# A change to a kernel

A Trainium2 kernel in raw Bass. Each change is traced through the code before it is run; then its result is given, and at the end why.

## The inputs

The reference program's inputs, by name, type and shape:

~~~text
x: float32 [50000, 128]
src: int32 [50000]
dst: int32 [50000]
edge_type_32: int32 [50000]
L0_gnn_Wl: float32 [128, 128]
L0_gnn_Wr: float32 [128, 128]
L0_gnn_att: float32 [4, 32]
L0_gnn_bias_conv: float32 [128]
L0_gnn_gn_weight: float32 [128]
L0_gnn_gn_bias: float32 [128]
L0_gnn_gn_mean_scale: float32 [128]
L1_gnn_basis: float32 [2, 4, 128, 128]
L1_gnn_comp: float32 [2, 32, 4]
L1_gnn_loop_w: float32 [2, 128, 128]
L1_gnn_bias: float32 [2, 128]
~~~

## The kernel

This version passes the check below. Parts that the changes do not touch are left out, as marked.

~~~python
from contextlib import ExitStack
import concourse.bass as bass
from concourse import mybir
F32 = mybir.dt.float32
I32 = mybir.dt.int32
ALU = mybir.AluOpType
ACT = mybir.ActivationFunctionType
AX = mybir.AxisListType
P = 128
D = 128
H = 4
C = D // H
# ... lines 13 to 37 left out
def after(eng, sem, count):
    if not isinstance(count, int) or count > 0:
        eng.wait_ge(sem, count)
CHAINS = 4
ROWS = 100
TE = 125
TILES_E = CHAINS * ROWS
# ... lines 45 to 58 left out
class Steps:
    def __init__(self, eng, sem):
        self.eng, self.sem, self.base, self.n, self.turns, self.per = eng, sem, 0, 0, None, 0
    def enter(self, turns, per):
        self.base, self.n, self.turns, self.per = self.base + self.n, 0, turns, per
    def leave(self, rounds):
        assert self.n == self.per, (self.n, self.per)
        self.base, self.n, self.turns = self.base + self.per * rounds, 0, None
# ... lines 67 to 69 left out
    def wait(self, upto=None):
        at = self.base + (self.n if upto is None else upto)
        self.eng.wait_ge(self.sem, at if self.turns is None else self.turns * self.per + at)
def in_pairs(eng, pair, rounds, steps=None):
    before = steps.n if steps else 0
# ... lines 75 to 97 left out
def node_rows(dram, i, s, rows, tiles):
    if rows == P:
        part = dram[bass.ds((2 * i + s) * GROUP, GROUP), :]
# ... lines 101 to 103 left out
def gnn_kernel(nc, x, src, dst, etype, Wl, Wr, att, bias_conv, gn_weight, gn_bias, gn_mean_scale,
               basis, comp, loop_w, bias, out):
    ctx = ExitStack()
    with ctx:
        def sb(name, shape, dt=F32):
            return ctx.enter_context(nc.sbuf_tensor(name, shape, dt))
        def sem(name):
            return ctx.enter_context(nc.semaphore(name))
        def sems(name):
            return [sem(f"{name}{k}") for k in range(2)]
# ... lines 114 to 137 left out
        slot_src = sb("slot_src", [P, TILES_E], I32)
# ... lines 139 to 148 left out
        drop_t = sb("drop_t", [CHAINS * H, 3, P])
        run_max = sb("run_max", [CHAINS * H, P])
        seg_max = sb("seg_max", [CHAINS * H, 2, P])
        exp_arg = sb("exp_arg", [CHAINS * H, 2, P])
        att_c = sb("att_c", [D, 1])
        att_heads = sb("att_heads", [D, CHAINS, CHAINS * H])
        join = sb("join", [1, 8, H])
        w_sum = sb("w_sum", [D, D])
        parts = sb("parts", [P, 2, 2, 16, H])
        shares = sb("shares", [P, 2, 2, 16, H])
        dens = sb("dens", [P, 2, 16, 2 * H])
        merge_s = sb("merge_s", [P, 4, 16, H])
        node_rel = sb("node_rel", [P, 4 * QUADS])
        lane = sb("lane", [P, P])
        lane_p = sb("lane_p", [P, 1])
        node_base = sb("node_base", [P, 4 * QUADS])
        tile_base = sb("tile_base", [P, 4])
        chain_gap = sb("chain_gap", [P, CHAINS])
        before_row = sb("before_row", [P, P])
        comp_x = sb("comp_x", [CHAINS * RELS, LAYERS, CHAINS, BASES])
        chain_f = sb("chain_f", [P, 8, CHAINS])
        edge_at = sb("edge_at", [ROWS, CHAINS], I32)
        end_at = sb("end_at", [1, 1], I32)
        tile_at = sb("tile_at", [P, 4], I32)
        node_at = sb("node_at", [P, 4], I32)
        neg_half = sb("neg_half", [P, NT])
        moments = sb("moments", [P, 3, 4, 2])
        norm_arg = sb("norm_arg", [P, 3, 4])
        norm = sb("norm", [P, 3, 2, 4])
        self_logit = sb("self_logit", [P, 4 * QUADS, H])
        ident = sb("ident", [P, P])
        ones = sb("ones", [P, P])
        w_lr = sb("w_lr", [D, 2 * D])
        att_b = sb("att_b", [P, D])
        conv_b = sb("conv_b", [P, D])
        gnw_b = sb("gnw_b", [P, D])
        gnb_b = sb("gnb_b", [P, D])
        gms_b = sb("gms_b", [P, D])
        bias_c = sb("bias_c", [D, LAYERS])
        lane_run = sb("lane_run", [P, P])
        basis_s = sb("basis_s", [D, LAYERS, BASES, D])
        loop_s = sb("loop_s", [D, LAYERS, D])
        rel_id = sb("rel_id", [P, RELS])
        gn_scale = sb("gn_scale", [P, D])
        gn_shift = sb("gn_shift", [P, D])
        gn_cols = sb("gn_cols", [D, 2])
        stat = sb("stat", [P, 6, D])
        unsorted = sb("unsorted", [P, 2])
        unsorted_i = sb("unsorted_i", [P, 1], I32)
        fix_s = sb("fix_s", [P, 8, H])
        idx_st = sb("idx_st", [P, 2, 2, EG], I32)
        bn6 = sb("bn6", [P, NT, 6])
        work = [sb(f"work{k}", [P, NT * (D + 2 * H) if k < 14 else 8 * D]) for k in range(16)]
        def tiles_of(k, tiles=NT, width=D):
            return work[k][:, 0:tiles * width].rearrange("p (t d) -> p t d", d=width)
        psum = [ctx.enter_context(nc.psum_tensor(f"bank{k}", [P, 512], F32)) for k in range(8)]
        cleared = sem("cleared")
        tables_in = sem("tables_in")
        weights_in = sem("weights_in")
        consts = sem("consts")
        order_seen, order_all, order_known = sem("order_seen"), sem("order_all"), sem("order_known")
        row_in, row_used, places_ok, moved, sorted_in = (
            sem("row_in"), sem("row_used"), sem("places_ok"), sem("moved"), sem("sorted_in"))
        branch_in = sem("branch_in")
        stage_done = sem("stage_done")
        passed = sem("passed")
        dve_steps = sem("dve_steps")
        pool_steps = sem("pool_steps")
# ... lines 217 to 223 stand in the diff
            sem("tx_ps"), sem("xs_cp"), sem("xd_cp"), sem("pj_ps"), sem("l_cp"), sem("m_cp"))
        lg_ps, arg_ok, tb_ps, ex_ok, v_ok, es_ok, ec_ps, ec_cp = (
            sem("lg_ps"), sem("arg_ok"), sem("tb_ps"), sem("ex_ok"), sem("v_ok"), sem("es_ok"),
            sem("ec_ps"), sem("ec_cp"))
        heads_ok = sem("heads_ok")
        qt_ps, qt_cp, qp_ps, ql_cp, qm_cp, ql_ok = (
            sem("qt_ps"), sem("qt_cp"), sem("qp_ps"), sem("ql_cp"), sem("qm_cp"), sem("ql_ok"))
        zero_ok, zero_out, join_in, join_arg, join_exp, join_ok, join_out = (
            sem("zero_ok"), sem("zero_out"), sem("join_in"), sem("join_arg"), sem("join_exp"), sem("join_ok"), sem("join_out"))
        pair_sel, ag_cp, ag_arg, ag_exp, cv_ok, cv_sq, cv_mm = (
            sem("pair_sel"), sem("ag_cp"), sem("ag_arg"), sem("ag_exp"), sem("cv_ok"), sem("cv_sq"), sem("cv_mm"))
        zeroed, gn_var, gn_std, gn_ok = sem("zeroed"), sem("gn_var"), sem("gn_std"), sem("gn_ok")
        gc_ps, gc_cp = sem("gc_ps"), sem("gc_cp")
        nx_t, nx_y, nx_m, nx_e, nx_w, nx_z, nx_v, nx_n, nx_ok = (
            sem("nx_t"), sem("nx_y"), sem("nx_m"), sem("nx_e"), sem("nx_w"), sem("nx_z"), sem("nx_v"), sem("nx_n"), sem("nx_ok"))
        row_ok, row_ps, pos_ok, slot_ok, slot_ps, slot_cp = (
            sem("row_ok"), sem("row_ps"), sem("pos_ok"), sem("slot_ok"), sem("slot_ps"), sem("slot_cp"))
        hot_ok, hot_ps, hot_cp, coef_ps, coef_cp = (
            sem("hot_ok"), sem("hot_ps"), sem("hot_cp"), sem("coef_ps"), sem("coef_cp"))
        rowt_out, dlast_out, dlast_in, tile_ok, tile_in = (
            sem("rowt_out"), sem("dlast_out"), sem("dlast_in"), sem("tile_ok"), sem("tile_in"))
        comp_zero, comp_in = sem("comp_zero"), sem("comp_in")
        r = ({n: sem(f"r_{n}") for n in (
# ... lines 247 to 253 stand in the diff
        def counts_before(l):
            last = QUADS - 1
            per = {"t_ps": ROWS, "t_cp": ROWS, "y_ps": TILES_E, "first": TILES_E, "y_used": TILES_E, "s_ok": ROWS,
                   "carry": ROWS - 1, "c_ps": ROWS, "c_cp": ROWS, "zero_ok": 1, "zero_out": 16,
                   "bridge_in": 16 * (CHAINS - 1), "bridge_ok": CHAINS - 1, "bridge_out": 16 * (CHAINS - 1),
# ... lines 259 to 265 stand in the diff
                "nh_out": [16 * len(range(k, QUADS, 3)) + 16 * (k == last % 3) for k in range(3)]}
            after_merge = {n: (l + 1) * v for n, v in with_first.items()}
            turns = {n: l + 1 + (stage_of_norm[n] if l >= 0 else 0) for n in lists_with_first}
            return ({n: l * v for n, v in per.items()} | after_merge
                    | {n: [l * v for v in vs] for n, vs in lists.items()}
                    | {n: [turns[n] * v for v in vs] for n, vs in lists_with_first.items()})
        merged_counts = {n: [v // (1 + stage_of_norm[n]) for v in counts_before(0)[n]] for n in ("n_in", "nh_out")}
        def alone(eng):
            eng.sem_inc(passed, 1)
        def end_stage(eng, k):
            eng.drain().then_inc(stage_done, 1)
            eng.wait_ge(stage_done, 5 * k)
        def end_pool_stage(k):
            pool = nc.gpsimd
            pool.sem_inc(stage_done, 1)
            pool.wait_ge(stage_done, 5 * k)
        def if_unsorted(eng):
            eng.wait_ge(order_known, 1)
            return eng.If(eng.value_load(unsorted_i[0:1, 0:1]) > 0)
        block = ctx.enter_context(nc.Block())
        below, dlast_b = (work[k][:, 0:TILES_E] for k in (2, 3))
        tile_node, fresh, rank = (tile_f[:, k, :, :] for k in range(3))
        dlast = chain_f[0:ROWS, 7, :]
        hot = [quad_of[:, 1024:1536] for quad_of in (work[10], work[12])]
        hot_t = [work[13][:, k * 512:(k + 1) * 512] for k in range(2)]
        node_row = work[13][:, 1024:1536].rearrange("p (g w) -> p g w", g=4)
        slot_tables = (slot_src, slot_dst, slot_row, slot_open, slot_node, slot_etype, slot_last)
        att_ps, lane_ps, rel_ps = psum[7][:, 0:D], psum[7][:, D:D + P], psum[7][:, D + P:D + P + RELS]
        logit_t = psum[4][0:CHAINS * H, 0:P]
        gain, gain_top = psum[5][:, 384:384 + CHAINS * H], psum[5][:, 448:448 + CHAINS * H]
        def of_row(table, i):
            return table[:, :].rearrange("p (c i) -> p c i", c=CHAINS)[:, :, i:i + 1]
        def quad(k, s, width=D):
            return work[k][:, s * 4 * width:(s + 1) * 4 * width].rearrange("p (t d) -> p t d", d=width)
        def packed(q, width):
            return quad((5, 0)[q % RING // 3], q % 3, width)
        def h_rows(q):
            return quad((6, 1)[q % RING // 3], q % 3)
        def pair_tiles(u):
            return quad_tiles(2 * u) + quad_tiles(2 * u + 1)
        def batch_tiles(v):
            return sum(quad_tiles(q) for q in range(4 * v, min(4 * v + 4, QUADS)))
        def sel_pair(u):
            return tiles_of((8, 9)[u % 2], pair_tiles(u), P)
        def agg_pair(u):
            return tiles_of((2, 3, 13, 15)[u % 4], pair_tiles(u))
        def own_pair(u):
            return tiles_of((6, 1, 14)[u % 3], pair_tiles(u))
        def merged_pair(u):
            return tiles_of((10, 7, 11)[u % 3], pair_tiles(u))
        def of_pair(pair, q):
            return pair(q // 2)[:, 4 * (q % 2):4 * (q % 2) + quad_tiles(q), :]
        def x_rows(q):
            return quad((11, 2)[q % RING // 3], q % 3)
        def addresses(eng, row, least=0):
            return nc.values_load_multi_w_load_instructions(
                row, engines=[eng.engine], min_val=least, max_val=N + CHAINS * GAP,
                skip_runtime_bounds_check_because="a rank is below the number of edges, plus a gap for each chain")[1]
        def load_packed(eng, l, q, first, last):
            last = min(last, quad_tiles(q))
            if first < last:
                for t, at in zip(range(first, last), addresses(eng, node_at[q:q + 1, first:last])):
                    eng.dma_start(packed(q, WIDTHS[l + 1])[:, t, :], w_d[l + 1][bass.ds(at, P), :]).then_inc(r["nw_in"][q % RING], 16)
        def wait_packed(eng, l, q):
            before = counts_before(l)["nw_in"][q % RING]
            eng.wait_ge(r["nw_in"][q % RING], before + 64 * (q // RING) + 16 * quad_tiles(q))
        def wait_rows(eng, l, q):
            before = counts_before(l)["n_in"][q % RING]
            eng.wait_ge(r["n_in"][q % RING], before + (32 if l == 1 else 16) * (q // RING + (2 if q == QUADS - 1 else 1)))
# ... lines 335 to 355 left out
        def saved(l, q):
            return (q_in if q % RING // 3 else xl_out)[q % 3] if l else r["nh_out"][q % 3]
        def wait_saved(eng, l, q, stores):
            base = merged_counts["nh_out"][q % 3]
            eng.wait_ge(saved(l, q), (2 * base if l and q % RING < 3 else base) + 16 * stores)
# ... lines 361 to 372 left out
        def _(sp):
# ... lines 374 to 397 left out
            with if_unsorted(sp):
# ... lines 399 to 405 left out
                def show_row(q):
                    after(sp, row_used, q)
                    sp.dma_start(out_idx[:, :], pad_d[bass.ds(q * ET, ET)].partition_broadcast(P)).then_inc(row_in, 16)
# ... lines 409 to 431 left out
            for h in range(H):
                sp.dma_start(drop_d[:, :, h, :], drops[:, :, :]).then_inc(drop_out, 16)
            sp.wait_ge(drop_out, 16 * H)
            def load_drop(i):
                if i >= 3:
                    sp.wait_ge(arg_ok, i - 2)
                sp.dma_start(drop_t[:, i % 3, :], drop_d[i].rearrange("c h p -> (c h) p")).then_inc(drop_in[i % 3], 16)
# ... lines 439 to 447 left out
            def save_sums(i):
# ... lines 449 to 451 left out
                for c, at in enumerate(addresses(sp, edge_at[i:i + 1, :])):
                    if i:
                        sp.wait_ge(ew_out[c], 16 * i)
                    sp.dma_start(w_d[0][bass.ds(at, TE), :], quad(3, i % 3, WIDE)[1:SLOTS, c, :]).then_inc(ew_out[c], 16)
# ... lines 456 to 466 left out
            sp.dma_start(w_d[0][bass.ds(end, P), :], work[15][:, 0:WIDE]).then_inc(zero_out, 16)
# ... lines 468 to 478 left out
            for k in range(3):
                sp.wait_ge(xl_out[k], merged_counts["nh_out"][k])
            for k, c in enumerate(range(CHAINS - 1, 0, -1)):
                head = work[5][:, 0:WIDE]
                at = addresses(sp, edge_at[0:1, c:c + 1], GAP)[0]
                sp.dma_start(head, w_d[0][bass.ds(at, P), :]).then_inc(join_in, 16)
                sp.wait_ge(join_ok, k + 1)
                sp.dma_start(w_d[0][bass.ds(at - GAP, P), :], head).then_inc(join_out, 16)
# ... lines 487 to 513 left out
            for q in range(3):
                sp.wait_ge(r["nh_out"][q], 16)
# ... lines 516 to 520 left out
            for l in range(LAYERS):
# ... lines 522 to 524 left out
                sp.dma_start(w_d[l + 1][bass.ds(end, P), :], work[15][:, 0:width]).then_inc(r["zero_out"], 16)
# ... lines 526 to 531 left out
                for i in range(ROWS):
                    sp.wait_ge(r["c_cp"], was["c_cp"] + i + 1)
                    for c, at in enumerate(addresses(sp, edge_at[i:i + 1, :])):
                        if i:
                            sp.wait_ge(r["w_out"][c], was["w_out"][c] + 16 * i)
                        sp.dma_start(w_d[l + 1][bass.ds(at, TE), :], quad(3, i % 3, width)[1:SLOTS, c, :]).then_inc(r["w_out"][c], 16)
                for c in range(CHAINS):
                    sp.wait_ge(r["w_out"][c], was["w_out"][c] + 16 * ROWS)
                for k, c in enumerate(range(CHAINS - 1, 0, -1)):
                    head = work[5][:, 0:width]
                    at = addresses(sp, edge_at[0:1, c:c + 1], GAP)[0]
                    sp.dma_start(head, w_d[l + 1][bass.ds(at, P), :]).then_inc(r["bridge_in"], 16)
                    sp.wait_ge(r["bridge_ok"], was["bridge_ok"] + k + 1)
                    sp.dma_start(w_d[l + 1][bass.ds(at - GAP, P), :], head).then_inc(r["bridge_out"], 16)
                    sp.wait_ge(r["bridge_out"], was["bridge_out"] + 16 * (k + 1))
                end_stage(sp, 4 + 2 * l)
                def load_group(q):
                    if q >= RING:
                        sp.wait_ge(r["m_ps"], was["m_ps"] + q - RING + 1)
                    load_packed(sp, l, q, 0, 2)
                    if q >= 3:
                        load_own_rows(q)
                def load_skip(q):
                    wait_own(sp, l, q)
                    if q >= RING:
                        sp.wait_ge(r["u_ok"], was["u_ok"] + q - RING + 1)
                    for to, part in run_rows(x1_d, q, x_rows(q), True):
                        sp.dma_start(to, part).then_inc(r["n_in"][q % RING], 16)
                for q in range(QUADS + 2):
                    if q < QUADS:
                        load_group(q)
                    if l and q >= 2:
                        load_skip(q - 2)
                end_stage(sp, 5 + 2 * l)
        @block.gpsimd
        def _(pool):
            st = Steps(pool, pool_steps)
            pool.iota(rel_id[:, :], [[1, RELS]], base=0, channel_multiplier=0,
                      allow_small_or_imprecise_dtypes=True).then_inc(consts, 1)
            st.did(pool.memset(ident[:, :], 0.0))
            st.wait()
            pool.affine_select(out=ident[:, :], in_=ident[:, :], compare_op=ALU.not_equal, fill=1.0,
                               base=0, pattern=[[-1, P]], channel_multiplier=1).then_inc(consts, 1)
            pool.memset(ones[:, :], 1.0).then_inc(consts, 1)
            pool.iota(edge_id[:, :], [[1, ET]], base=0, channel_multiplier=ET).then_inc(consts, 1)
            pool.iota(lane[:, :], [[1, P]], base=0, channel_multiplier=0,
                      allow_small_or_imprecise_dtypes=True).then_inc(consts, 1)
            pool.iota(lane_run[:, :], [[1, 4], [4, P // 4]], base=0, channel_multiplier=0,
                      allow_small_or_imprecise_dtypes=True).then_inc(consts, 1)
            pool.iota(lane_p[:, :], [[0, 1]], base=0, channel_multiplier=1,
                      allow_small_or_imprecise_dtypes=True).then_inc(consts, 1)
            pool.iota(node_base[:, :], [[P, 4 * QUADS]], base=0, channel_multiplier=0,
                      allow_small_or_imprecise_dtypes=True).then_inc(consts, 1)
            pool.iota(tile_base[:, :], [[P, 4]], base=0, channel_multiplier=4 * P,
                      allow_small_or_imprecise_dtypes=True).then_inc(consts, 1)
            pool.iota(chain_gap[:, :], [[GAP, CHAINS]], base=0, channel_multiplier=0,
                      allow_small_or_imprecise_dtypes=True).then_inc(consts, 1)
            pool.memset(neg_half[:, :], -0.5).then_inc(consts, 1)
            pool.sem_inc(consts, 1)
            def column(s, k, t):
                return bass.IndirectOffsetOnAxis(ap=idx_st[:, s, k, t:t + 1], axis=0)
            pool.wait_ge(order_seen, 1)
            pool.partition_all_reduce(unsorted[:, 1:2], unsorted[:, 0:1], P, bass.bass_isa.ReduceOp.max).then_inc(order_all, 1)
            with if_unsorted(pool):
                pool.wait_ge(places_ok, 1)
                pool.wait_ge(branch_in, 16 * 6)
                for k, (table, dram) in enumerate(zip((src_i, dst_i, etype_i), sorted_d)):
                    def move(g):
                        after(pool, moved, 16 * (k * ET + g * EG))
                        at = bass.ds(g * EG, EG)
                        pool.tensor_copy(idx_st[:, 0, 0, :], xr_idx[:, at])
                        pool.tensor_copy(idx_st[:, 0, 1, :], table[:, at])
                        pool.drain()
                        alone(pool)
                        for t in range(EG):
                            pool.indirect_dma_start(dram, column(0, 0, t), idx_st[:, 0, 1, t:t + 1], None,
                                                    bounds_check=E - 1, oob_is_err=False).then_inc(moved, 16)
                    in_pairs(pool, move, EGROUPS)
                pool.wait_ge(moved, 16 * 3 * ET)
            pool.wait_ge(idx_cp, 2)
            for i in range(ROWS):
                if i >= 3:
                    pool.wait_ge(tx_ps, i - 2)
# ... lines 615 to 622 stand in the diff
                pool.indirect_dma_start(node_row[:, g, :], None, rowt_d,
                                        bass.IndirectOffsetOnAxis(ap=tile_at[:, g:g + 1], axis=0)).then_inc(tile_in, 16)
            end_pool_stage(1)
            for q in range(QUADS):
                after(pool, r["nh_out"][q % 3], 16 * (q // 3))
                pool.wait_ge(cv_ok, q // 2 + 1)
                for to, part in node_quad(conv_d, q, of_pair(merged_pair, q), False):
                    pool.dma_start(to, part).then_inc(r["nh_out"][q % 3], 16)
            for k in range(3):
                pool.wait_ge(r["nh_out"][k], merged_counts["nh_out"][k])
            end_pool_stage(2)
            def inverse_row_deviation(q):
                n, k = quad_tiles(q), q % 3
                pool.wait_ge(nx_v, q + 1)
                if q >= 3:
                    pool.wait_ge(nx_ok, q - 2)
                pool.tensor_scalar(norm[:, k, 1, 0:n], moments[:, k, 0:n, 0], -1.0, None, ALU.mult)
                st.did(pool.tensor_tensor(norm[:, k, 0, 0:n], norm_arg[:, k, 0:n], neg_half[:, 0:n], ALU.pow))
                st.wait()
                pool.tensor_tensor(norm[:, k, 1, 0:n], norm[:, k, 1, 0:n], norm[:, k, 0, 0:n], ALU.mult).then_inc(nx_n, 1)
            for q in range(QUADS):
                inverse_row_deviation(q)
            for k in range(3):
                pool.wait_ge(xl_out[k], counts_before(0)["nh_out"][k])
            end_pool_stage(3)
            for l in range(LAYERS):
                was = counts_before(l)
                for i in range(ROWS):
# ... lines 651 to 659 stand in the diff
                    pool.wait_ge(r["var_ok"], was["var_ok"] + q + 1)
                    if q >= 3:
                        pool.wait_ge(r["nh_ok"], was["nh_ok"] + q - 2)
                        pool.wait_ge(r["nd_ok"], was["nd_ok"] + q - 2)
                    pool.tensor_scalar(norm[:, k, 1, 0:n], moments[:, k, 0:n, 0], -1.0, None, ALU.mult)
                    st.did(pool.tensor_tensor(norm[:, k, 0, 0:n], norm_arg[:, k, 0:n], neg_half[:, 0:n], ALU.pow))
                    st.wait()
                    pool.tensor_tensor(norm[:, k, 1, 0:n], norm[:, k, 1, 0:n], norm[:, k, 0, 0:n], ALU.mult).then_inc(r["norm_ok"], 1)
                def save_group(q):
                    pool.wait_ge(r["nh_ok"], was["nh_ok"] + q + 1)
                    for to, part in run_rows(h1_d, q, result_rows(0, q), False):
                        pool.dma_start(to, part).then_inc(saved(0, q), 16)
                for q in range(QUADS):
                    if l:
                        inverse_deviation(q)
                    else:
                        save_group(q)
                depth = RING if l else 3
                for q in range(QUADS - depth, QUADS):
                    wait_saved(pool, l, q, q // depth + (2 if q == QUADS - 1 else 1))
                end_pool_stage(5 + 2 * l)
        @block.tensor
        def _(pe):
            pe.wait_ge(consts, 12)
            A, B, LEFT, BOTH, SMALL, HOT = (psum[k] for k in (0, 1, 2, 3, 4, 6))
            pe.wait_ge(idx_ok, 1)
            for k in range(2):
                for c in range(CHAINS):
                    last = pe.transpose(psum[1 + k][:, c * ROWS:(c + 1) * ROWS], slots[:, k, c, :], ident[0:ROWS, 0:ROWS])
                last.then_inc(idx_ps, 1)
            pe.wait_ge(row_ok, 1)
            pe.matmul(psum[0][0:ROWS, 0:CHAINS], before_row[0:ROWS, 0:ROWS], chain_f[0:ROWS, 0, :], start=True, stop=True)
            pe.matmul(psum[0][:, CHAINS:2 * CHAINS], ones[0:ROWS, :], chain_f[0:ROWS, 0, :], start=True, stop=True).then_inc(row_ps, 1)
            pe.wait_ge(slot_ok, 1)
            for k in range(2, 7):
                for c in range(CHAINS):
                    last = pe.transpose(psum[1 + k][:, c * ROWS:(c + 1) * ROWS], slots[:, k, c, :], ident[0:ROWS, 0:ROWS])
                last.then_inc(slot_ps, 1)
            pe.wait_ge(weights_in, 16 * 11)
            pe.wait_ge(pos_ok, 1)
# ... lines 700 to 706 stand in the diff
                    pe.wait_ge(qt_cp, min(i - 1, QUADS))
                for c in range(CHAINS):
                    pe.transpose(A[:, c * P:(c + 1) * P], quad(0, i % 3)[:, c, :], ident[:, :])
                for c in range(CHAINS):
                    last = pe.transpose(B[:, c * P:(c + 1) * P], quad(1, i % 3)[:, c, :], ident[:, :])
                last.then_inc(tx_ps, 1)
            def project_edges(i):
                pe.wait_ge(xs_cp, i + 1)
                pe.wait_ge(xd_cp, i + 1)
                if i >= 2:
                    pe.wait_ge(ql_cp, min(i - 1, QUADS))
                    pe.wait_ge(qm_cp, min(i - 1, QUADS))
                both = slice(i % 2 * 512, (i % 2 + 1) * 512)
                pe.matmul(BOTH[:, :], w_lr[:, 0:D], work[5][:, both], start=True, stop=False)
                pe.matmul(BOTH[:, :], w_lr[:, D:2 * D], work[6][:, both], start=False, stop=True)
                for c in range(CHAINS):
                    last = pe.matmul(LEFT[:, c * P:(c + 1) * P], quad(5, i % 2)[:, c, :], w_lr[:, 0:D], start=True, stop=True)
                last.then_inc(pj_ps, 1)
            def turn_own(q):
                pe.wait_ge(q_in[q % 3], 16 * (q // 3 + 1) + (16 if q == QUADS - 1 else 0))
                pe.wait_ge(xs_cp, q + 2)
                for t in range(4):
                    last = pe.transpose(A[:, t * P:(t + 1) * P], quad(9, q % 3)[:, t, :], ident[:, :])
                last.then_inc(qt_ps, 1)
            def project_own(q):
                pe.wait_ge(qt_cp, q + 1)
                pe.wait_ge(l_cp, q + 2)
                pe.wait_ge(m_cp, q + 2)
                for t in range(4):
                    at = slice(t * P, (t + 1) * P)
                    pe.matmul(LEFT[:, at], quad(10, q % 2)[:, t, :], w_lr[:, 0:D], start=True, stop=True)
                    last = pe.matmul(BOTH[:, at], quad(10, q % 2)[:, t, :], w_sum[:, :], start=True, stop=True)
                last.then_inc(qp_ps, 1)
            def logits(i):
                pe.wait_ge(m_cp, i + 1)
                pe.wait_ge(heads_ok, 1)
                if i:
                    pe.wait_ge(ex_ok, i)
                for c in range(CHAINS):
                    pe.matmul(logit_t, att_heads[:, c, :], quad(8, i % 2)[:, c, :], start=c == 0, stop=False)
                    last = pe.matmul(logit_t, att_heads[:, c, :], quad(14, i % 2)[:, c, :], start=False, stop=c == CHAINS - 1)
                last.then_inc(lg_ps, 1)
            def turn_back(i):
                pe.wait_ge(arg_ok, i + 1)
                n = CHAINS * H
                pe.transpose(SMALL[:, P:P + n], exp_arg[:, i % 2, :], ident[0:n, 0:n])
                pe.transpose(SMALL[:, P + n:P + 2 * n], seg_max[:, i % 2, :], ident[0:n, 0:n]).then_inc(tb_ps, 1)
            def compact(i):
                pe.wait_ge(es_ok, i + 1)
                pe.wait_ge(v_ok, i + 1)
                if i:
                    pe.wait_ge(ec_cp, i)
                if (i + 2) % 4 == 2:
                    pe.wait_ge(hot_cp, (i + 2) // 4 + 1)
                if (i + 2) % 4 == 3 and i + 2 < ROWS:
                    pe.wait_ge(coef_cp, (i + 2) // 4 + 1)
                for c in range(CHAINS):
                    o = c % 2 * WIDE
                    last = pe.matmul(psum[5 + c // 2][0:SLOTS, o:o + WIDE], quad(4, i % 3, SLOTS)[:, c, :],
                                     quad(2, i % 3, WIDE)[:, c, :], start=True, stop=True)
                last.then_inc(ec_ps, 1)
            def weigh(i):
                n = i // 4
                if i % 4 in (1, 2) and i >= 2:
                    pe.wait_ge(ec_cp, i - 1)
                if i % 4 == 1:
                    pe.wait_ge(hot_ok, n + 1)
                    if n:
                        pe.wait_ge(coef_cp, n)
# ... lines 776 to 794 left out
                if i >= 2:
                    compact(i - 2)
                if 1 <= i <= ROWS:
                    turn_back(i - 1)
                if 1 <= i <= QUADS:
                    project_own(i - 1)
                if i < ROWS:
                    weigh(i)
            end_stage(pe, 1)
            pe.wait_ge(zeroed, 1)
            for b in range(2):
                pe.matmul(psum[b][:, :], ones[:, :], work[12][:, 0:512], start=True, stop=False, skip_group_check=True)
            def gather_sums(q):
                pe.wait_ge(pair_sel, q // 2 + 1)
                wait_packed(pe, -1, q)
                if q >= 2:
                    pe.wait_ge(ag_cp, q - 1)
                for t in range(quad_tiles(q)):
                    o = t % 2 * (D + 2 * H)
                    last = pe.matmul(psum[2 + 2 * (q % 2) + t // 2][:, o:o + D + 2 * H], of_pair(sel_pair, q)[:, t, :],
                                     packed(q, WIDE)[:, t, 0:D + 2 * H], start=True, stop=True)
                last.then_inc(r["m_ps"], 1)
            def sums(q):
                pe.wait_ge(cv_sq, q + 1)
                n = quad_tiles(q)
                whole = n if tile_rows(4 * q + n - 1) == P else n - 1
                for b, rows in enumerate((of_pair(merged_pair, q), quad(4, q % 3))):
                    last = pe.matmul(psum[b][:, 0:whole * D], ones[:, :], rows[:, 0:whole, :].rearrange("p t d -> p (t d)"),
                                     start=False, stop=False, skip_group_check=True)
                    if whole < n:
                        last = pe.matmul(psum[b][:, whole * D:n * D], ones[0:TAIL, :], rows[0:TAIL, whole, :],
                                         start=False, stop=False, skip_group_check=True)
                last.then_inc(cv_mm, 1)
            for u in range(PAIRS + 5):
                if u < PAIRS:
                    gather_sums(2 * u)
                    gather_sums(2 * u + 1)
                if u >= 5:
                    sums(2 * u - 10)
                    sums(2 * u - 9)
            end_stage(pe, 2)
            pe.transpose(psum[6][:, 0:P], gn_scale[:, :], ident[:, :])
            pe.transpose(psum[6][:, P:2 * P], gn_shift[:, :], ident[:, :]).then_inc(gc_ps, 1)
            def turn_conv(q):
                pe.wait_ge(r["n_in"][q % RING], merged_counts["n_in"][q % RING] + 32 * (q // RING + 1 + (q == QUADS - 1)))
                if q >= 2:
                    pe.wait_ge(nx_y, q - 1)
                for t in range(quad_tiles(q)):
                    rows = tile_rows(4 * q + t)
                    last = pe.transpose(psum[q % 2][:, t * P:t * P + rows], conv_rows(q)[0:rows, t, :], ident[0:rows, 0:rows])
                last.then_inc(nx_t, 1)
            def turn_terms(q):
                to = psum[2 + q % 4]
                pe.wait_ge(nx_w, q + 1)
                if q >= 4:
                    pe.wait_ge(nx_ok, q - 3)
                for t in range(quad_tiles(q)):
                    rows, at = tile_rows(4 * q + t), slice(t * D, (t + 1) * D)
                    pe.matmul(to[0:rows, at], ident[0:rows, 0:rows], skip_rows(q)[0:rows, t, :], start=True, stop=False)
                    last = pe.matmul(to[0:rows, at], quad(7, q % 3)[:, t, 0:rows], ident[:, :], start=False, stop=True)
                last.then_inc(nx_z, 1)
            for q in range(QUADS + 2):
                if q < QUADS:
                    turn_conv(q)
                if q >= 2:
                    turn_terms(q - 2)
            end_stage(pe, 3)
            for l in range(LAYERS):
# ... lines 863 to 869 stand in the diff
                        last = pe.transpose(psum[0][:, c * P:(c + 1) * P], quad(0, i % 3)[:, c, :], ident[:, :])
                    last.then_inc(r["t_ps"], 1)
                def expand(i, c):
                    k = CHAINS * i + c
                    if c == 0:
                        pe.wait_ge(r["t_cp"], was["t_cp"] + i + 1)
                    if k >= 5:
                        pe.wait_ge(r["y_used"], was["y_used"] + k - 4)
                    pe.matmul(psum[YBANKS[k % 5]][:, :], quad(1, i % 2)[:, c, :],
                              basis_s[:, l, :, :].rearrange("k b n -> k (b n)"), start=True, stop=True).then_inc(r["y_ps"], 1)
                def compact(i):
                    pe.wait_ge(r["s_ok"], was["s_ok"] + i + 1)
                    pe.wait_ge(r["y_used"], was["y_used"] + CHAINS * (i + 1))
                    if i:
                        pe.wait_ge(r["carry"], was["carry"] + i)
                        pe.wait_ge(r["c_cp"], was["c_cp"] + i)
                    for c in range(CHAINS):
                        o = (c % per_bank) * width
                        last = pe.matmul(psum[5 + c // per_bank][0:SLOTS, o:o + width], quad(4, i % 3, SLOTS)[:, c, :],
                                         quad(2, i % 3, width)[:, c, :], start=True, stop=True)
                    last.then_inc(r["c_ps"], 1)
                def turn_nodes(q):
                    wait_own(pe, l, q)
                    if q >= 2:
                        pe.wait_ge(r["nt_cp"], was["nt_cp"] + q - 1)
                    for t in range(quad_tiles(q)):
                        rows = tile_rows(4 * q + t)
                        last = pe.transpose(psum[q % 2][:, t * P:t * P + rows], h_rows(q)[0:rows, t, :], ident[0:rows, 0:rows])
                    last.then_inc(r["nt_ps"], 1)
                turn(0)
                for i in range(ROWS):
                    expand(i, 0)
                    expand(i, 1)
                    if i + 1 < ROWS:
                        turn(i + 1)
                    expand(i, 2)
                    if i >= 2:
                        compact(i - 2)
                    expand(i, 3)
                compact(ROWS - 2)
                compact(ROWS - 1)
                pe.wait_ge(r["t_cp"], was["t_cp"] + ROWS)
                turn_nodes(0)
                end_stage(pe, 4 + 2 * l)
                def update(q):
                    n, m = quad_tiles(q), quad_columns(q)
                    to = psum[2 + q % 3]
                    pe.wait_ge(r["nt_cp"], was["nt_cp"] + q + 1)
                    pe.wait_ge(r["sel_ok"], was["sel_ok"] + q + 1)
                    if q >= 3:
                        pe.wait_ge(r["th_ok"], was["th_ok"] + q - 2)
                    pe.matmul(to[:, 0:m], loop_s[:, l, :], work[7][:, (q % 2) * 512:(q % 2) * 512 + m],
                              start=True, stop=False, skip_group_check=True)
                    wait_packed(pe, l, q)
                    for t in range(n):
                        rows, sel = tile_rows(4 * q + t), quad(8, q % 3)[:, t, :]
                        if q < QUADS - 1:
                            at = to[:, :].rearrange("d (t p) -> d t p", t=4)[:, :, t * P // 4:(t + 1) * P // 4]
                            last = pe.matmul(at, packed(q, D)[:, t, :], sel.rearrange("r (t p) -> r t p", t=4),
                                             start=False, stop=t == n - 1, skip_group_check=True)
                        else:
                            last = pe.matmul(to[:, t * P:t * P + rows], packed(q, D)[:, t, :], sel[:, 0:rows],
                                             start=False, stop=t == n - 1, skip_group_check=True)
                    last.then_inc(r["m_ps"], 1)
                def turn_back(q):
                    pe.wait_ge(r["th_ok"], was["th_ok"] + q + 1)
                    if q >= 3:
                        pe.wait_ge(r[("nh_ok", "u_ok")[l]], was[("nh_ok", "u_ok")[l]] + q - 2)
                    for t in range(quad_tiles(q)):
# ... lines 939 to 950 left out
        def _(act):
# ... lines 952 to 978 left out
            def own_projected(q):
                act.wait_ge(qp_ps, q + 1)
                after(act, xl_out[q % 3], 16 * (q // 3))
# ... lines 982 to 1089 left out
            def normalised(q):
                k = q % 3
                act.wait_ge(nx_n, q + 1)
                after(act, xl_out[k], merged_counts["nh_out"][k] + 16 * (q // 3))
# ... lines 1094 to 1112 left out
            for l in range(LAYERS):
# ... lines 1114 to 1132 left out
                def compacted(i):
                    act.wait_ge(r["c_ps"], was["c_ps"] + i + 1)
                    if i >= 3:
                        for c in range(CHAINS):
                            act.wait_ge(r["w_out"][c], was["w_out"][c] + 16 * (i - 2))
# ... lines 1138 to 1206 left out
        def _(dve):
# ... lines 1208 to 1225 left out
            with if_unsorted(dve):
# ... lines 1227 to 1239 left out
                with dve.Fori(0, P) as q:
# ... lines 1241 to 1249 left out
                    with dve.Fori(0, ET // 4) as c:
                        at = bass.ds(c * 4, 4)
# ... lines 1252 to 1258 left out
                with dve.Fori(0, ET - 1) as c:
                    dve.tensor_tensor(row_f, shifted[:, bass.ds(c + 1, ET)], shifted[:, ET:2 * ET], ALU.is_equal)
# ... lines 1261 to 1287 left out
            for table, v in ((slot_r, -1.0), (slot_o, 0.0), (slot_n, 0.0), (slot_e, -1.0), (slot_l, 0.0)):
                st.did(dve.memset(table, v))
# ... lines 1290 to 1371 left out
            def maxima(i):
# ... lines 1373 to 1376 left out
                dve.wait_ge(drop_in[i % 3], 16 * (i // 3 + 1))
# ... lines 1378 to 1533 left out
            def merged(u):
# ... lines 1535 to 1537 left out
                for q in (2 * u, 2 * u + 1):
                    wait_rows(dve, -1, q)
                    after(dve, r["nh_out"][q % 3], 16 * (q // 3 - 1))
# ... lines 1541 to 1751 left out
~~~

## The check

Each version is built for the chip and then run in the instruction-level simulator with its race detector on. The run must end, and the outputs must be finite and agree with the reference within bounds. A version can fail by a data race, a semaphore race, a deadlock, NaN or inf, wrong values, a read of memory that it has not written, or a refusal by the build. The simulator fills memory that was never written with NaN and refuses most reads of bytes that still belong to an earlier tile. The race detector takes semaphore waits and drains, with what follows from them, as order. Queue order serves between TensorE's matmuls and transposes, except in the row-tile case below; on another engine it does not order a compute instruction's write after an earlier compute instruction's read, whatever the distance. It also counts as data races, when nothing orders them, two engines on one PSUM bank and 32-partition quadrant, reads included; two matmuls from different row tiles of one tiling mode into one bank and quadrant; and two Pool instructions in which different Q7 cores both read or both write the same 16 partitions, the cores being counted from each operand's start partition. A wait on an engine's compute instruction covers its earlier compute instructions. Most reads of SBUF or PSUM bytes last written under another tensor's name are refused, padding included.

## Change 1, to the kernel above

~~~diff
--- before.py
+++ after.py
@@ -217,7 +217,7 @@
         act_steps = sem("act_steps")
         idx_ok, idx_ps, idx_cp = sem("idx_ok"), sem("idx_ps"), sem("idx_cp")
         drop_out, e_in, drop_in, q_in, xl_out, ew_out = (
-            sem("drop_out"), [sem(f"e_in{k}") for k in range(3)], [sem(f"drop_in{k}") for k in range(3)],
+            sem("drop_out"), sems("e_in"), [sem(f"drop_in{k}") for k in range(3)],
             [sem(f"q_in{k}") for k in range(3)], [sem(f"xl_out{k}") for k in range(3)],
             [sem(f"ew_out{c}") for c in range(CHAINS)])
         tx_ps, xs_cp, xd_cp, pj_ps, l_cp, m_cp = (
@@ -247,7 +247,7 @@
             "t_ps", "t_cp", "y_ps", "first", "y_used", "s_ok", "carry", "c_ps", "c_cp",
             "zero_ok", "zero_out", "bridge_in", "bridge_ok", "bridge_out",
             "nt_ps", "nt_cp", "sel_ok", "m_ps", "b_ps", "th_ok", "u_ok", "var_ok", "norm_ok", "nh_ok", "nd_ok")}
-            | {n: [sem(f"r_{n}{k}") for k in range(3)] for n in ("h_in", "nh_out")}
+            | {"h_in": sems("r_h_in"), "nh_out": [sem(f"r_nh_out{k}") for k in range(3)]}
             | {n: [sem(f"r_{n}{k}") for k in range(RING)] for n in ("n_in", "nw_in")}
             | {"w_out": [sem(f"r_w_out{c}") for c in range(CHAINS)]})
         stage_of_norm = {"n_in": 2, "nw_in": 0, "nh_out": 1}
@@ -259,7 +259,7 @@
                    "nt_ps": QUADS, "nt_cp": QUADS, "nh_ok": QUADS, "sel_ok": QUADS,
                    "b_ps": QUADS, "th_ok": QUADS, "u_ok": 0, "var_ok": 0, "norm_ok": 0, "nd_ok": 0}
             with_first = {"m_ps": QUADS}
-            lists = {"h_in": [64 * len(range(k, ROWS, 3)) for k in range(3)], "w_out": [16 * ROWS] * CHAINS}
+            lists = {"h_in": [32 * ROWS] * 2, "w_out": [16 * ROWS] * CHAINS}
             lists_with_first = {
                 "n_in": [16 * len(range(k, QUADS, RING)) + 16 * (k == last % RING) for k in range(RING)],
                 "nw_in": [64 * len(range(k, QUADS, RING)) - 16 * (k == last % RING) for k in range(RING)],
@@ -615,8 +615,9 @@
                 for c in range(CHAINS):
                     a = c * ROWS + i
                     for k, table in ((0, slot_src), (1, slot_dst)):
+                        after(pool, e_in[k], 16 * (CHAINS * i + c))
                         pool.indirect_dma_start(quad(k, i % 3)[:, c, :], None, x,
-                                                bass.IndirectOffsetOnAxis(ap=table[:, a:a + 1], axis=0)).then_inc(e_in[i % 3], 16)
+                                                bass.IndirectOffsetOnAxis(ap=table[:, a:a + 1], axis=0)).then_inc(e_in[k], 16)
             pool.wait_ge(tile_ok, 1)
             pool.wait_ge(rowt_out, 32)
             for g in range(4):
@@ -651,9 +652,10 @@
                     if i >= 3:
                         pool.wait_ge(r["t_ps"], was["t_ps"] + i - 2)
                     for c in range(CHAINS):
-                        a = c * ROWS + i
+                        a, k = c * ROWS + i, c % 2
+                        after(pool, r["h_in"][k], was["h_in"][k] + 16 * (2 * i + c // 2))
                         pool.indirect_dma_start(quad(0, i % 3)[:, c, :], None, (x1_d, h1_d)[l],
-                                                bass.IndirectOffsetOnAxis(ap=slot_src[:, a:a + 1], axis=0)).then_inc(r["h_in"][i % 3], 16)
+                                                bass.IndirectOffsetOnAxis(ap=slot_src[:, a:a + 1], axis=0)).then_inc(r["h_in"][k], 16)
                 end_pool_stage(4 + 2 * l)
                 def inverse_deviation(q):
                     n, k = quad_tiles(q), q % 3
@@ -700,7 +702,8 @@
             pe.wait_ge(slot_cp, 5)
             pe.wait_ge(comp_in, 16 * CHAINS * LAYERS)
             def turn_edges(i):
-                pe.wait_ge(e_in[i % 3], 128 * (i // 3 + 1))
+                for k in range(2):
+                    pe.wait_ge(e_in[k], 16 * CHAINS * (i + 1))
                 if i:
                     pe.wait_ge(xd_cp, i)
                 if i >= 2:
@@ -863,7 +866,8 @@
                 was, width = counts_before(l), D
                 per_bank = 4
                 def turn(i):
-                    pe.wait_ge(r["h_in"][i % 3], was["h_in"][i % 3] + 64 * (i // 3 + 1))
+                    for k in range(2):
+                        pe.wait_ge(r["h_in"][k], was["h_in"][k] + 32 * (i + 1))
                     if i:
                         pe.wait_ge(r["t_cp"], was["t_cp"] + i)
                     for c in range(CHAINS):
~~~

### Trace

1. The hunks, in order.
 - `e_in` goes from three semaphores to `sems("e_in")`, which makes two.
 - `r["h_in"]` goes from three to two, while `nh_out` keeps three under its old names.
 - `counts_before` gets `"h_in": [32 * ROWS] * 2`.
 - The Pool edge gathers into `quad(k, i % 3)` (work[0], work[1]) gain an `after(...)` and count on `e_in[k]`.
 - The Pool layer gathers into `quad(0, i % 3)` gain an `after(...)` and count on `r["h_in"][c % 2]`.
 - `turn_edges` and `turn` on the tensor queue wait on both semaphores.
 - No buffer, bank or shape moves.

2. Names and build. `sems` is defined above its use and returns a list for `range(2)`, giving `e_in0`, `e_in1`, `r_h_in0` and `r_h_in1`. The unpacking into `drop_out, e_in, drop_in, q_in, xl_out, ew_out` still has six values on its right. In `r`, the dict `{"h_in": ..., "nh_out": ...}` supplies both keys, and `nh_out` still has indices 0 to 2. Two fewer semaphores are allocated in total, so the 256 of the core are no nearer. Does any unseen line index `e_in[2]` or `h_in[2]`? The printed uses are all changed, and the left-out lines cannot be examined.

3. Edge gathers, first trips. At i=0, c=0, k=0 the count is 16*0, so `after` emits nothing, and the DMA brings `e_in[0]` to 16. k=1 does likewise on `e_in[1]`. At c=1 the wait is 16 on each, at c=2 it is 32, at c=3 it is 48. After row 0 each stands at 64. `turn_edges(0)` waits for 16*4*1 = 64 on both. These agree.

4. Middle and last trips. At i=50, c=0 the Pool waits for 16*200 = 3200, the total of 200 earlier gathers on that semaphore. After c=3 it is 3264, and `turn_edges(50)` wants 64*51 = 3264. At i=99, c=3 the wait is 16*399 = 6384, the gather makes 6400, and `turn_edges(99)` wants 6400. No wait exceeds what is produced.

5. Can a count be filled by the wrong DMA? The Trainium skill's DMA page warns that two DMAs in flight on one semaphore can let a partial wait pass early. Here gather n on `e_in[k]` is issued only after the Pool has seen 16n, so at most one gather per semaphore is in flight. The value 64*(i+1) is reached only when the last of the sixteen increments of chain 3 in row i lands, every earlier gather having finished. Gathers of the other table count elsewhere. The suspicion of a semaphore race closes on `after(pool, e_in[k], 16 * (CHAINS * i + c))`.

6. Does the tensor queue read both tables' data in order? `quad(0, i % 3)` comes from k=0 and `quad(1, i % 3)` from k=1. The loop `for k in range(2)` waits for both before the first transpose, so each read is covered by the semaphore that its writer raised.

7. Reuse of the three slots. Row 3 writes slot 0, which row 0 used. The Pool's `pool.wait_ge(tx_ps, i - 2)` asks for 1, and `last.then_inc(tx_ps, 1)` stands on the last transpose of row 0, covering its earlier ones. Row 99 waits for 97, which is row 96, the previous user of slot 0. The new waits come after this one and remove nothing from it. Two gathers over the same slot three rows apart are also ordered by the chain of completions.

8. Could the new waits form a cycle? The Pool at gather n waits only for gather n-1 on the same semaphore, already issued and needing nothing further from the Pool program. Row 3 needs `tx_ps` 1, which needs row 0's gathers, complete without row 3. The tensor queue's other waits, `xd_cp` and `qt_cp`, concern consumers behind it and are as before. Between rows no gather is held back by a later instruction. No cycle appears; only overlap shrinks.

9. Layer gathers. For i=0 in layer 0, `was["h_in"]` is [0, 0]. c=0 and c=1 have count 0 and emit no wait; c=2 waits for 16 on semaphore 0, c=3 for 16 on semaphore 1. Both then reach 32, which is what `turn(0)` asks. At i=50, c=0 waits for 16*100 = 1600, which is 50 rows times 32; c=2 waits for 1616; `turn(50)` asks 1632. At i=99 the last waits are 16*199 = 3184 and the end value is 3200, with `turn(99)` asking 3200.

10. Across layers. `l * v` gives 3200 for l=1, equal to `[32 * ROWS]`. At l=1, i=0 the Pool waits for 3200, already met by layer 0's last gathers, and `turn(0)` asks 3232, which needs the new ones. Old constants such as `64 * len(range(k, ROWS, 3))` have no remaining printed user. `merged_counts` takes only `n_in` and `nh_out`, so nothing shifts there. `counts_before(-1)` has a negative `h_in`, but its printed users take `nw_in` and `n_in`.

11. Stage ends. `end_pool_stage` raises `stage_done` without a drain, and the Pool never awaits the last gathers itself. `turn(ROWS - 1)` does await them for all four chains, then `end_stage(pe, 4 + 2 * l)` drains, and all engines need `5 * k`. So later loads into work[0] through `packed` come after both writer and reader. Stage 1 has the same shape through `turn_edges(99)`.

12. Rebinding of `k`. The Pool loop now sets `k = c % 2` in the block's scope. `inverse_deviation` assigns its own `k`, `save_group` has none, and `move`, which closes over the outer `k`, has already been traced by `in_pairs`. Nothing changes meaning.

13. Weighing. No count, slot or order fails in the printed lines. The riskiest access is the transpose of `quad(1, i % 3)` from a table on its own semaphore, closed by `pe.wait_ge(e_in[k], 16 * CHAINS * (i + 1))` over both k, together with the single gather in flight. What remains is an unseen user of the old third semaphore. The forecast is a pass, slower.

Verdict before the run: it passes the check (chance of passing: 95 in 100).

### Result

The version passed the check. It also gave the right result on a Trainium2 chip.

## Why change 1 passed

A near version failed with a semaphore race:

~~~text
SemaphoreRace: Pool (I-17805) waits for semaphore $122 e_in0 >= 16, which can be met by Pool (I-17799) (incremented it to 16) and also by Pool (I-17802) (incremented it to 32): on hardware the wait may pass after either.
~~~

From that version to this one:

~~~diff
--- before.py
+++ after.py
@@ -218,5 +218,5 @@
         idx_ok, idx_ps, idx_cp = sem("idx_ok"), sem("idx_ps"), sem("idx_cp")
         drop_out, e_in, drop_in, q_in, xl_out, ew_out = (
-            sem("drop_out"), [sem(f"e_in{k}") for k in range(3)], [sem(f"drop_in{k}") for k in range(3)],
+            sem("drop_out"), sems("e_in"), [sem(f"drop_in{k}") for k in range(3)],
             [sem(f"q_in{k}") for k in range(3)], [sem(f"xl_out{k}") for k in range(3)],
             [sem(f"ew_out{c}") for c in range(CHAINS)])
@@ -248,5 +248,5 @@
             "zero_ok", "zero_out", "bridge_in", "bridge_ok", "bridge_out",
             "nt_ps", "nt_cp", "sel_ok", "m_ps", "b_ps", "th_ok", "u_ok", "var_ok", "norm_ok", "nh_ok", "nd_ok")}
-            | {n: [sem(f"r_{n}{k}") for k in range(3)] for n in ("h_in", "nh_out")}
+            | {"h_in": sems("r_h_in"), "nh_out": [sem(f"r_nh_out{k}") for k in range(3)]}
             | {n: [sem(f"r_{n}{k}") for k in range(RING)] for n in ("n_in", "nw_in")}
             | {"w_out": [sem(f"r_w_out{c}") for c in range(CHAINS)]})
@@ -260,5 +260,5 @@
                    "b_ps": QUADS, "th_ok": QUADS, "u_ok": 0, "var_ok": 0, "norm_ok": 0, "nd_ok": 0}
             with_first = {"m_ps": QUADS}
-            lists = {"h_in": [64 * len(range(k, ROWS, 3)) for k in range(3)], "w_out": [16 * ROWS] * CHAINS}
+            lists = {"h_in": [32 * ROWS] * 2, "w_out": [16 * ROWS] * CHAINS}
             lists_with_first = {
                 "n_in": [16 * len(range(k, QUADS, RING)) + 16 * (k == last % RING) for k in range(RING)],
@@ -609,9 +609,4 @@
                     in_pairs(pool, move, EGROUPS)
                 pool.wait_ge(moved, 16 * 3 * ET)
-            def two_before_landed(landed, per_row, i, j, base=(0, 0, 0)):
-                if j < 2:
-                    i, j = i - 1, j + per_row
-                if i >= 0:
-                    pool.wait_ge(landed[i % 3], base[i % 3] + 16 * (per_row * (i // 3) + j - 1))
             pool.wait_ge(idx_cp, 2)
             for i in range(ROWS):
@@ -621,7 +616,7 @@
                     a = c * ROWS + i
                     for k, table in ((0, slot_src), (1, slot_dst)):
-                        two_before_landed(e_in, 2 * CHAINS, i, 2 * c + k)
+                        after(pool, e_in[k], 16 * (CHAINS * i + c))
                         pool.indirect_dma_start(quad(k, i % 3)[:, c, :], None, x,
-                                                bass.IndirectOffsetOnAxis(ap=table[:, a:a + 1], axis=0)).then_inc(e_in[i % 3], 16)
+                                                bass.IndirectOffsetOnAxis(ap=table[:, a:a + 1], axis=0)).then_inc(e_in[k], 16)
             pool.wait_ge(tile_ok, 1)
             pool.wait_ge(rowt_out, 32)
@@ -658,8 +653,8 @@
                         pool.wait_ge(r["t_ps"], was["t_ps"] + i - 2)
                     for c in range(CHAINS):
-                        a = c * ROWS + i
-                        two_before_landed(r["h_in"], CHAINS, i, c, was["h_in"])
+                        a, k = c * ROWS + i, c % 2
+                        after(pool, r["h_in"][k], was["h_in"][k] + 16 * (2 * i + c // 2))
                         pool.indirect_dma_start(quad(0, i % 3)[:, c, :], None, (x1_d, h1_d)[l],
-                                                bass.IndirectOffsetOnAxis(ap=slot_src[:, a:a + 1], axis=0)).then_inc(r["h_in"][i % 3], 16)
+                                                bass.IndirectOffsetOnAxis(ap=slot_src[:, a:a + 1], axis=0)).then_inc(r["h_in"][k], 16)
                 end_pool_stage(4 + 2 * l)
                 def inverse_deviation(q):
@@ -708,5 +703,6 @@
             pe.wait_ge(comp_in, 16 * CHAINS * LAYERS)
             def turn_edges(i):
-                pe.wait_ge(e_in[i % 3], 128 * (i // 3 + 1))
+                for k in range(2):
+                    pe.wait_ge(e_in[k], 16 * CHAINS * (i + 1))
                 if i:
                     pe.wait_ge(xd_cp, i)
@@ -871,5 +867,6 @@
                 per_bank = 4
                 def turn(i):
-                    pe.wait_ge(r["h_in"][i % 3], was["h_in"][i % 3] + 64 * (i // 3 + 1))
+                    for k in range(2):
+                        pe.wait_ge(r["h_in"][k], was["h_in"][k] + 32 * (i + 1))
                     if i:
                         pe.wait_ge(r["t_cp"], was["t_cp"] + i)
~~~

The weak point is a Pool gather waiting on a count that two gathers in flight could both supply. In the near version `two_before_landed` let two edge gathers fly on one `e_in[i % 3]`. By its formula, row 0, c=1, k=0 (j=2) waits for 16*(0+2-1) = 16, while c=0's k=0 and k=1 gathers are both issued on `e_in0` and neither has been awaited. The message shows this: the wait `e_in0 >= 16` can be met by I-17799 or I-17802; the row and chain are likely, since the message does not name them.

Here each table has its own semaphore, and `after(pool, e_in[k], 16 * (CHAINS * i + c))` demands the full total of earlier gathers on it before the next issue. One gather per semaphore is in flight, so two can overlap in all without sharing a count. The tensor queue needs both: 64*(i+1) on each.

The layer gathers alternate by `c % 2`, with `was["h_in"][k] + 16 * (2 * i + c // 2)` and `32 * (i + 1)` on both. The total 32*100 = 3200 per layer matches `32 * ROWS`.

The rule comes from the message, and the DMA page warns of the same hazard: completions of a later DMA can fill an earlier DMA's count.

The trace in hindsight. The forecast was right. Step 5 decided it: one gather in flight per semaphore, by the `after` before each issue; steps 3, 4 and 9 supply counts that recount correctly.

Step 11 is false in "the Pool never awaits the last gathers itself": in layer 1, row 0, c=0 and c=1 wait for 3200 on the two `h_in` semaphores, which is the full total of layer 0, as step 10 says. By the Pool's own `wait_ge` calls it holds for the stage end and for the last gathers of `e_in` and layer 1.

Step 12 rests on the left-out body of `in_pairs`; steps 2 and 10 could check only printed users. The pass settles the doubt over an unseen user of a third semaphore as far as the check reaches; the chip result was also right.

To carry over. When DMAs that were counted in a batch are throttled by intermediate waits, check that each increment issued so far on that semaphore is either counted by the wait or ordered after the increments that it counts, and that overlapping DMAs which a wait must tell apart count on different semaphores, with the reader waiting on all of them.
